# A change to a kernel

A Trainium2 kernel in raw Bass. Each change is traced through the code before it is run; then its result is given, and at the end why.

## The inputs

From the reference program:

~~~python
kernel_name = 'mk_flamingo_gated_d1_seqx_r4_4848b8'
~~~

The reference program's inputs, by name, type and shape:

~~~text
x: float32 [16, 112, 512]
ctx_2048: float32 [16, 375, 512]
mask_BxS2_ik0: int32 [16, 375]
g_xattn: float32 [1]
g_ffn: float32 [1]
L0_xattn_Wq: float32 [512, 512]
L0_xattn_bq: float32 [512]
L0_xattn_Wk: float32 [512, 512]
L0_xattn_bk: float32 [512]
L0_xattn_Wv: float32 [512, 512]
L0_xattn_bv: float32 [512]
L0_xattn_Wo: float32 [512, 512]
L0_xattn_bo: float32 [512]
L0_xattn_ln_gamma: float32 [512]
L0_xattn_ln_beta: float32 [512]
L0_xattn_residual_scale: float32 []
L0_ffn_lut: float32 [16]
L0_ffn_gate_idx: int32 [1376, 512]
L0_ffn_up_idx: int32 [1376, 512]
L0_ffn_down_idx: int32 [512, 1376]
~~~

## The kernel

This version passes the check below. Parts that the changes do not touch are left out, as marked.

~~~python
from contextlib import ExitStack
import concourse.bass as bass
from concourse import mybir
B, S, T, H, NH = 16, 112, 375, 512, 16
INTER = 1376
P = 128
HD = H // NH
KT = H // P
HG = P // HD
NG = NH // HG
TT = 3
TP = T // TT
TE = T + 1
ROWS = B * S
CB = 4
NC = B // CB
CH = CB * S
GC = HG * S
JT = -(-INTER // P)
JW = [min(P, INTER - j * P) for j in range(JT)]
JCOL = [j * (2 * KT * P + H) for j in range(JT)]
WCOLS = JCOL[-1] + 2 * KT * JW[-1] + H
LATE = 2
LATE_COL = JCOL[JT - LATE]
LB = 2
LP = LATE_COL // (B * LB)
LW = LB * LP
assert LW * B == LATE_COL
LATE_PIECES = [(n, LATE_COL + n * LP, min(LP, WCOLS - LATE_COL - n * LP)) for n in range(-(-(WCOLS - LATE_COL) // LP))]
LUT = 16
NPAIR = LUT // 2
MASK_BITS = 14
EPS_LN = 1e-5
EPS_PROBS = 1e-8
SCORE_SCALE = HD ** -0.5
CLIP_HI = float(2.718281828459045 ** 50.0)
CLIP_LO = float(2.718281828459045 ** -50.0)
RES_MAX = 0.3
def flamingo_kernel(nc, ins, out_t):
    fp32, fp32r, bf16 = mybir.dt.float32, mybir.dt.float32r, mybir.dt.bfloat16
    i32, u16 = mybir.dt.int32, mybir.dt.uint16
    ALU = mybir.AluOpType
    ACT = mybir.ActivationFunctionType
    def need(engine, sem, value):
        if isinstance(value, int) and value <= 0:
            return
        assert isinstance(value, int) or value.min_val > 0
        engine.wait_ge(sem, value)
    def need_apart(engine, sem, value):
        need(engine, sem, value)
        engine.nop(nofuse=True)
    q_dram = nc.dram_tensor("q_parts", (P, 2, NG, ROWS), fp32, kind="Internal").ap()
    w_dram = nc.dram_tensor("w_parts", (P, 2, WCOLS), fp32, kind="Internal").ap()
    xn_dram = nc.dram_tensor("xn_parts", (P, 2, KT, ROWS), fp32, kind="Internal").ap()
    x1_dram = nc.dram_tensor("x1_rows_t", (P, KT, ROWS), fp32, kind="Internal").ap()
    top = ExitStack()
    with top:
        def sb(stack, name, shape, dt=fp32):
            return stack.enter_context(nc.sbuf_tensor(name, shape, dt))
        def ps(stack, name, shape, dt=fp32):
            return stack.enter_context(nc.psum_tensor(name, shape, dt))
        def sem(name):
            return top.enter_context(nc.semaphore(name))
# ... lines 64 to 71 left out
        gates = sb(top, "gates", [P, 2])
        tanh_g = sb(top, "tanh_g", [P, 2])
        res = sb(top, "res", [P, 2])
        att = ExitStack()
        wk = [sb(att, f"wk{i}", [P, KT, H], fp32r) for i in range(2)]
        wv = [sb(att, f"wv{i}", [P, KT, H], fp32r) for i in range(2)]
        wo = [sb(att, f"wo{i}", [P, KT, H], fp32r) for i in range(2)]
        bq = sb(att, "bq", [P, KT])
        bk = sb(att, "bk", [P, KT])
        bv = sb(att, "bv", [P, NG])
        bo = sb(att, "bo", [P, H])
        gamma = sb(att, "gamma", [P, H])
        beta = sb(att, "beta", [P, H])
        mask = sb(att, "mask", [TP, TT, B], i32)
        prob_cap = sb(att, "prob_cap", [TP, TT, B])
        idx = sb(att, "idx", [P, LW], i32)
        bit0 = sb(att, "bit0", [P, LW], u16)
        pair_id = sb(att, "pair_id", [P, LW], u16)
        pair_mask = sb(att, "pair_mask", [P, NPAIR, LW], u16)
        w_val = [sb(att, f"w_val{i}", [P, LP]) for i in range(2)]
        w_hi = [sb(att, f"w_hi{i}", [P, LP], fp32r) for i in range(2)]
        w_lo = [sb(att, f"w_lo{i}", [P, LP], fp32r) for i in range(2)]
        pre = ExitStack()
        stage = [sb(pre, f"stage{i}", [P, KT, H]) for i in range(2)]
        wq = [sb(pre, f"wq{i}", [P, KT, H], fp32r) for i in range(2)]
# ... lines 97 to 103 left out
        qneg = sb(pre, "qneg", [S, CB])
        bv_p = [sb(pre, f"bv_p{i}", [P, KT, S], fp32r) for i in range(2)]
        q_out = sb(pre, "q_out", [P, 2, 2, CH], fp32r)
        c_const = sem("c_const")
        c_mask = sem("c_mask")
        c_w = [sem(f"c_w{i}") for i in range(2)]
        c_x = [sem(f"c_x{i}") for i in range(2)]
# ... lines 111 to 138 left out
        w_stored = [sem(f"w_stored{i}") for i in range(2)]
        def lookup_masks(dve, r, n, width):
            need(dve, pair_done, NPAIR * n)
            low = idx[:].bitcast(u16)[:, 0:2 * width:2]
            nc.vector.tensor_scalar(bit0[:, 0:width], low, 1, None, ALU.bitwise_and).then_inc(bits_done, 1)
            nc.vector.tensor_scalar(pair_id[:, 0:width], low, MASK_BITS, None, ALU.bitwise_and).then_inc(bits_done, 1)
            need(dve, picked, 7 * n)
            dve.wait_ge(bits_done, 2 * r + 2)
            for j in range(1, NPAIR):
                nc.vector.tensor_scalar(pair_mask[:, j, 0:width], pair_id[:, 0:width], float(2 * j), None,
                                        ALU.is_equal).then_inc(masks_done, 1)
        def lookup_pair(act, r, n, k, width, j):
            part = slice(k * LP, k * LP + width)
# ... lines 152 to 160 left out
        def lookup_pick(dve, r, n, k, width, j):
            if j == 1 and k == 0:
                dve.wait_ge(masks_done, 7 * (r + 1))
            if j > 1:
                dve.wait_ge(picked, 7 * n + j - 1)
            need_apart(dve, pair_done, NPAIR * n + j + 1)
            nc.vector.copy_predicated(w_val[k][:, 0:width], pair_mask[:, j, k * LP:k * LP + width],
                                      pair_ps[(k + j) % 2][:, 0:width]).then_inc(picked, 1)
        def lookup_hi(act, r, n, k, width):
            act.wait_ge(picked, 7 * (n + 1))
            need(act, w_stored[k], 32 * r)
            nc.scalar.activation(w_hi[k][:, 0:width], w_val[k][:, 0:width], ACT.Copy).then_inc(w_hi_done, 1)
        def lookup_lo(pool, n, k, width):
            pool.wait_ge(w_hi_done, n + 1)
            nc.gpsimd.tensor_tensor(w_lo[k][:, 0:width], w_val[k][:, 0:width], w_hi[k][:, 0:width],
                                    ALU.subtract).then_inc(w_lo_done, 1)
        def lookup_store(sp, n, k, width, col):
            sp.wait_ge(w_lo_done, n + 1)
            sp.dma_start(w_dram[:, 0, bass.ds(col, width)], w_hi[k][:, 0:width].bitcast(fp32))\
                .then_inc(w_stored[k], 16)
            sp.dma_start(w_dram[:, 1, bass.ds(col, width)], w_lo[k][:, 0:width].bitcast(fp32))\
                .then_inc(w_stored[k], 16)
        N_CONST = 11
        hs_banks = score_ps + pv_ps
        with nc.Block() as block:
            @block.sync
            def _(sp):
                sp.dma_start(xq[0][:], ins["x4"][0]).then_inc(c_x[0], 16)
                sp.dma_start(stage[0][:], ins["wq"]).then_inc(c_w[0], 16)
                sp.dma_start(xq[1][:], ins["x4"][1]).then_inc(c_x[1], 16)
                for tile, name in ((bq, "bq"), (bk, "bk"), (bv, "bv"), (bo, "bo"), (gamma, "gamma"), (beta, "beta"),
                                   (lut, "lut")):
                    sp.dma_start(tile[:], ins[name]).then_inc(c_const, 16)
                sp.dma_start(gates[:, 0:1], ins["g_xattn"]).then_inc(c_const, 16)
                sp.dma_start(gates[:, 1:2], ins["g_ffn"]).then_inc(c_const, 16)
                sp.dma_start(res[:, 0:1], ins["res"]).then_inc(c_const, 16)
                sp.dma_start(mask[:], ins["mask"]).then_inc(c_const, 16)
                sp.dma_start(stage[1][:], ins["wk"]).then_inc(c_w[1], 16)
                sp.wait_ge(wq_lo, 1)
                sp.dma_start(stage[0][:], ins["wv"]).then_inc(c_w[0], 16)
                sp.wait_ge(hs_done, CB)
                sp.dma_start(xq[0][:], ins["x4"][2]).then_inc(c_x[0], 16)
                for c in range(NC):
                    for m in range(KT):
                        sp.wait_ge(q_lo, KT * c + m + 1)
                        sp.dma_start(q_dram[:, :, m, bass.ds(c * CH, CH)], q_out[:, m % 2, :, :].bitcast(fp32))\
                            .then_inc(q_stored[m % 2], 16)
                        if m == 2 and c == 0:
                            sp.wait_ge(w_lo_pool, 1)
                            sp.dma_start(stage[1][:], ins["wo"]).then_inc(c_w[1], 16)
                        if m == 3 and c == 0:
                            sp.wait_ge(hs_done, 2 * CB)
                            sp.dma_start(xq[1][:], ins["x4"][3]).then_inc(c_x[1], 16)
                for i in range(2):
                    sp.wait_ge(q_stored[i], 16 * NC * KT // 2)
            @block.gpsimd
            def _(pool):
                nc.gpsimd.memset(ident[:], 0.0).then_inc(c_ident, 1)
                nc.gpsimd.memset(neg_half[:], -0.5).then_inc(neg_half_set, 1)
                pool.wait_ge(c_ident, 1)
                nc.gpsimd.affine_select(out=ident[:], in_=ident[:], compare_op=ALU.not_equal, fill=1.0, base=0,
                                        pattern=[[-1, P]], channel_multiplier=1).then_inc(c_ident, 1)
                pool.wait_ge(neg_half_set, 1)
                def normalise(c):
                    pool.wait_ge(q_stats, 2 * CB * (c + 1))
                    nc.gpsimd.tensor_scalar(qvar[:], qmv[:, :, 1], EPS_LN, 1.0, ALU.add, ALU.mult).then_inc(q_pool, 1)
                    nc.gpsimd.tensor_scalar(qneg[:], qmv[:, :, 0], -1.0, 0.0, ALU.mult, ALU.add).then_inc(q_pool, 1)
                    pool.wait_ge(q_pool, 2 * (c + 1))
                    nc.gpsimd.tensor_tensor(qrstd[:], qvar[:], neg_half[0:S, :], ALU.pow).then_inc(q_rstd, 1)
                    pool.wait_ge(q_rstd, c + 1)
                    need(pool, hs_tr, KT * c)
                    for i in range(CB):
                        nc.gpsimd.tensor_scalar(hs[:, i, :], xq[c % 2][:, i, :], qneg[:, i:i + 1], qrstd[:, i:i + 1],
                                                ALU.add, ALU.mult).then_inc(hs_done, 1)
                def split_lo(i, dst):
                    pool.wait_ge(wsplit_hi, i + 1)
                    nc.gpsimd.tensor_tensor(dst[1][:], stage[i % 2][:], dst[0][:], ALU.subtract).then_inc(w_lo_pool, 1)
                normalise(0)
                normalise(1)
                split_lo(1, wk)
                normalise(2)
                split_lo(2, wv)
                normalise(3)
                split_lo(3, wo)
            @block.scalar
            def _(act):
                def split_hi(i, dst):
                    act.wait_ge(c_w[i % 2], 16 * (i // 2 + 1))
                    nc.scalar.activation(dst[0][:], stage[i % 2][:], ACT.Copy).then_inc(wsplit_hi, 1)
                def hs_high(c):
                    for k in range(KT):
                        act.wait_ge(hs_tr, KT * c + k + 1)
                        if k == 0:
                            need(act, q_mm, KT * (c - 1))
                        nc.scalar.activation(hs_t[c % 2][0][:, k, :], hs_banks[k][:, 0:CH], ACT.Copy).then_inc(hs_hi, 1)
                split_hi(0, wq)
                act.wait_ge(c_const, 16 * N_CONST)
                nc.scalar.activation(tanh_g[:], gates[:], ACT.Tanh).then_inc(tanh_done, 1)
                nc.scalar.activation(bv_p[0][:], bv[:].unsqueeze(2).broadcast_to([P, KT, S]), ACT.Copy).then_inc(bv_split, 1)
                hs_high(0)
                split_hi(1, wk)
                for c in range(NC):
                    for m in range(KT):
                        if m == 2 and c + 1 < NC:
                            hs_high(c + 1)
                        act.wait_ge(q_mm, KT * c + m + 1)
                        need(act, q_stored[m % 2], 16 * ((KT * c + m) // 2))
                        nc.scalar.activation(q_out[:, m % 2, 0, :], work[m % 2][:, 0:CH], ACT.Identity,
                                             bias=bq[:, m:m + 1]).then_inc(q_hi, 1)
                    if c < 2:
                        split_hi(c + 2, (wv, wo)[c])
            @block.vector
            def _(dve):
                def stats(c):
                    dve.wait_ge(c_x[c % 2], 16 * (c // 2 + 1))
                    for i in range(CB):
                        nc.vector.bn_stats(qstats[:, i, :], xq[c % 2][:, i, :]).then_inc(q_stats, 1)
                    dve.wait_ge(q_stats, 2 * CB * c + CB)
                    need(dve, hs_done, CB * c)
                    for i in range(CB):
                        nc.vector.bn_aggr(qmv[:, i, :], qstats[:, i, :]).then_inc(q_stats, 1)
                def hs_low(c):
                    for k in range(KT):
                        dve.wait_ge(hs_hi, KT * c + k + 1)
                        nc.vector.tensor_tensor(hs_t[c % 2][1][:, k, :], hs_banks[k][:, 0:CH], hs_t[c % 2][0][:, k, :],
                                                ALU.subtract).then_inc(hs_lo, 1)
                stats(0)
                dve.wait_ge(wsplit_hi, 1)
                nc.vector.tensor_tensor(wq[1][:], stage[0][:], wq[0][:], ALU.subtract).then_inc(wq_lo, 1)
                hs_low(0)
                stats(1)
                dve.wait_ge(c_const, 16 * N_CONST)
                nc.vector.tensor_tensor(lut_step[:], lut[:, 1:LUT:2], lut[:, 0:LUT:2], ALU.subtract).then_inc(consts_done, 1)
                nc.vector.tensor_scalar(res[:, 0:1], res[:, 0:1], 0.0, RES_MAX, ALU.max, ALU.min).then_inc(cap_done, 1)
                dve.wait_ge(tanh_done, 1)
                nc.vector.tensor_scalar(gamma[:], gamma[:], tanh_g[:, 0:1], None, ALU.mult).then_inc(cap_done, 1)
                nc.vector.tensor_scalar(beta[:], beta[:], tanh_g[:, 0:1], None, ALU.mult).then_inc(cap_done, 1)
                dve.wait_ge(cap_done, 1)
                nc.vector.tensor_tensor(res[:, 1:2], res[:, 0:1], res[:, 0:1], ALU.mult).then_inc(cap_done, 1)
                nc.vector.tensor_scalar(prob_cap[:], mask[:], 0.5, CLIP_HI, ALU.is_gt, ALU.mult).then_inc(cap_done, 1)
                dve.wait_ge(cap_done, 5)
                nc.vector.tensor_scalar(prob_cap[:], prob_cap[:], CLIP_LO, None, ALU.max).then_inc(cap_done, 1)
                dve.wait_ge(bv_split, 1)
                nc.vector.tensor_tensor(bv_p[1][:], bv[:].unsqueeze(2).broadcast_to([P, KT, S]), bv_p[0][:], ALU.subtract)\
                    .then_inc(bv_split, 1)
                for c in range(NC):
                    for m in range(KT):
                        if m == 2 and c + 1 < NC:
                            hs_low(c + 1)
                        dve.wait_ge(q_hi, KT * c + m + 1)
                        nc.vector.scalar_tensor_tensor(q_out[:, m % 2, 1, :], work[m % 2][:, 0:CH], bq[:, m:m + 1],
                                                       q_out[:, m % 2, 0, :], ALU.add, ALU.subtract).then_inc(q_lo, 1)
                        if m == 2 and c + 2 < NC:
                            stats(c + 2)
                dve.wait_ge(bo_mm, 1)
                nc.vector.tensor_tensor(bo[0:S, :], work[0][0:S, :], bo[0:S, :], ALU.add).then_inc(cap_done, 1)
            @block.tensor
            def _(pe):
                def transposes(c):
                    pe.wait_ge(hs_done, CB * (c + 1))
                    need(pe, hs_lo, KT * c)
                    for k in range(KT):
                        for i in range(CB):
                            mm = nc.tensor.transpose(hs_banks[k][:, i * S:(i + 1) * S], hs[:, i, k * P:(k + 1) * P],
                                                     ident[0:S, 0:S])
                        mm.then_inc(hs_tr, 1)
                pe.wait_ge(c_ident, 2)
                transposes(0)
                pe.wait_ge(wq_lo, 1)
                for c in range(NC):
                    pe.wait_ge(hs_lo, KT * (c + 1))
                    for m in range(KT):
                        if m == 2 and c + 1 < NC:
                            transposes(c + 1)
                        need(pe, q_lo, KT * c + m - 1)
                        for n, (a, b) in enumerate(((0, 0), (0, 1), (1, 0))):
                            for k in range(KT):
                                mm = nc.tensor.matmul(work[m % 2][:, 0:CH], wq[a][:, k, m * P:(m + 1) * P],
                                                      hs_t[c % 2][b][:, k, :], start=(n == 0 and k == 0),
                                                      stop=(n == 2 and k == KT - 1))
                        mm.then_inc(q_mm, 1)
                pe.wait_ge(w_lo_pool, 3)
                pe.wait_ge(bv_split, 2)
                pe.wait_ge(q_lo, KT * NC - 1)
                for n, (a, b) in enumerate(((0, 0), (0, 1), (1, 0))):
                    for k in range(KT):
                        mm = nc.tensor.matmul(work[0][0:S, :], bv_p[a][:, k, :], wo[b][:, k, :],
                                              start=(n == 0 and k == 0), stop=(n == 2 and k == KT - 1))
                mm.then_inc(bo_mm, 1)
        pre.close()
        ctx_in = sb(att, "ctx_in", [P, KT, T])
        ctx_t = [[sb(att, f"ctx_t{s}{i}", [P, KT, TE], fp32r) for i in range(2)] for s in range(2)]
        k_t = [[sb(att, f"k_t{s}{i}", [P, NG, TE], fp32r) for i in range(2)] for s in range(2)]
        val = [sb(att, f"val{s}", [TP, TT, NH // 2, 3, HD]) for s in range(2)]
        q_blk = sb(att, "q_blk", [P, 2, NG, GC], fp32r)
# ... lines 356 to 366 left out
        rs_b = sb(att, "rs_b", [S, 6])
        xn_p = sb(att, "xn_p", [P, 2, KT, S], fp32r)
        x1_t = sb(att, "x1_t", [P, KT, S])
        ctx_loaded = sem("ctx_loaded")
        q_loaded = sem("q_loaded")
        x_loaded = [sem(f"x_loaded{i}") for i in range(2)]
        idx_loaded = sem("idx_loaded")
        zeroed = sem("zeroed")
        ctx_hi = sem("ctx_hi")
        ctx_lo = sem("ctx_lo")
        k_mm = sem("k_mm")
        k_hi = sem("k_hi")
        k_lo = sem("k_lo")
        v_mm = sem("v_mm")
# ... lines 381 to 398 left out
        rows_stored = sem("rows_stored")
# ... lines 400 to 402 left out
        LN = 7
        LNP = 7
        def live(b):
            return not isinstance(b, int) or 0 <= b < B
        def all_iterations(engine, iteration):
            for b in range(-1, 3):
                iteration(b, b % 2)
            with engine.Fori(3, B - 4, 2) as i:
                iteration(i, 1)
                iteration(i + 1, 0)
            for b in range(B - 3, B + 2):
                iteration(b, b % 2)
        with nc.Block() as block:
# ... lines 416 to 531 left out
            def _(act):
                def split_ctx(n, s):
                    act.wait_ge(ctx_loaded, 16 * (n + 1))
                    need(act, v_mm, TT * (n - 1))
                    nc.scalar.activation(ctx_t[s][0][:, :, 0:T], ctx_in[:], ACT.Copy).then_inc(ctx_hi, 1)
# ... lines 537 to 583 left out
                    def look():
                        if live(b):
                            lookup_pair(act, *next(steps))
# ... lines 587 to 589 left out
                    def va(t):
                        if live(b + 1):
                            value(b + 1, 1 - s, t)
# ... lines 593 to 615 left out
                    if live(b):
                        lookup_hi(act, b, LB * b, 0, LP)
                    look(); look(); va(2)
                split_ctx(0, 0)
                all_iterations(act, iteration)
            @block.vector
            def _(dve):
                for s in range(2):
                    for i in range(2):
                        nc.vector.memset(ctx_t[s][i][:, :, T:TE].bitcast(fp32), 0.0).then_inc(zeroed, 1)
                for s in range(2):
                    nc.vector.memset(val[s][:, :, :, 1, :], 1.0).then_inc(zeroed, 1)
                nc.vector.memset(q_blk[:].bitcast(fp32), 0.0).then_inc(zeroed, 1)
                def clip(b, g, t):
                    dve.wait_ge(exp_done, TT * (NG * b + g) + t + 1)
                    p_ = prob[g % 2][:, t, :]
                    nc.vector.tensor_scalar(p_, p_, CLIP_LO, prob_cap[:, t, bass.ds(b, 1)], ALU.max, ALU.min)\
                        .then_inc(clip_done, 1)
# ... lines 634 to 688 left out
                    def look():
                        if live(b):
                            lookup_pick(dve, *next(steps))
                    def lns(b, *ks):
                        if live(b):
                            for k in ks:
                                ln(b, k)
# ... lines 696 to 715 left out
            def _(pool):
                def split_ctx(n, s):
                    pool.wait_ge(ctx_hi, n + 1)
                    nc.gpsimd.tensor_tensor(ctx_t[s][1][:, :, 0:T], ctx_in[:], ctx_t[s][0][:, :, 0:T], ALU.subtract)\
                        .then_inc(ctx_lo, 1)
# ... lines 721 to 727 left out
                def ln(b, k):
# ... lines 729 to 752 left out
                    else:
                        pool.wait_ge(ln_pool, done + 6)
                        nc.gpsimd.tensor_tensor(rs_b[:, 4:5], rs_b[:, 3:4], neg_half[0:S, 0:1], ALU.pow)\
                            .then_inc(ln_pool, 1)
                def iteration(b, s):
                    def lns(b, *ks):
                        if live(b):
                            for k in ks:
                                ln(b, k)
# ... lines 762 to 770 left out
                    if live(b):
                        lookup_lo(pool, LB * b, 0, LP)
                    lns(b - 1, 0, 1, 2)
                split_ctx(0, 0)
                all_iterations(pool, iteration)
            @block.sync
            def _(sp):
                def load_ctx(n):
                    need(sp, ctx_lo, n)
                    sp.dma_start(ctx_in[:], ins["ctx"][n]).then_inc(ctx_loaded, 16)
                def load_q(b):
                    need(sp, scores_done, TT * NG * b)
                    for j in range(HG):
                        sp.dma_start(q_blk[j * HD:(j + 1) * HD, :, :, j * S:(j + 1) * S].bitcast(fp32),
                                     q_dram[j * HD:(j + 1) * HD, :, :, bass.ds(b * S, S)]).then_inc(q_loaded, 16)
                def load_x(b, s):
                    need(sp, xb_done, b - 1)
                    sp.dma_start(xr[s][:], ins["x"][bass.ds(b * S, S), :]).then_inc(x_loaded[s], 16)
                def load_idx(b):
                    sp.wait_ge(bits_done, 2 * (b))
                    sp.dma_start(idx[:], ins["idx"][:, bass.ds(b * LW, LW)]).then_inc(idx_loaded, 16)
                def store_rows(b):
                    sp.wait_ge(xn_lo, b + 1)
                    sp.dma_start(xn_dram[:, :, :, bass.ds(b * S, S)].rearrange("p a k s -> p (a k) s"),
                                 xn_p[:].rearrange("p a k s -> p (a k) s").bitcast(fp32)).then_inc(rows_stored, 16)
                    sp.wait_ge(x1_copied, b + 1)
                    sp.dma_start(x1_dram[:, :, bass.ds(b * S, S)], x1_t[:]).then_inc(rows_stored, 16)
                def iteration(b, s):
                    if live(b + 3):
                        load_ctx(b + 3)
                    if live(b - 1):
                        lookup_store(sp, LB * (b - 1) + 1, 1, LP, (b - 1) * LW + LP)
                    if live(b + 1) and live(b):
                        load_idx(b + 1)
                        load_q(b + 1)
                        load_x(b + 1, 1 - s)
                    if live(b - 2):
                        store_rows(b - 2)
                    if live(b):
                        lookup_store(sp, LB * b, 0, LP, b * LW)
                load_ctx(0)
                sp.wait_ge(zeroed, 7)
                load_q(0)
                load_idx(0)
                load_x(0, 0)
                load_ctx(1)
                all_iterations(sp, iteration)
                for k in range(LB):
                    sp.wait_ge(w_stored[k], 32 * (B))
                sp.wait_ge(rows_stored, 32 * B)
        att.close()
        ffn = ExitStack()
        wf = [sb(ffn, f"wf{i}", [P, WCOLS], fp32r) for i in range(2)]
        xf = [sb(ffn, f"xf{s}", [P, 2, KT, CH], fp32r) for s in range(2)]
        x1f = sb(ffn, "x1f", [P, 2, KT, CH])
        silu = [sb(ffn, f"silu{s}", [P, CH]) for s in range(2)]
        hid = [sb(ffn, f"hid{s}", [P, CH]) for s in range(2)]
        hid_p = [[sb(ffn, f"hid_p{s}{i}", [P, CH], fp32r) for i in range(2)] for s in range(2)]
        idx2 = [sb(ffn, f"idx2{i}", [P, LP], i32) for i in range(2)]
        bit0_2 = sb(ffn, "bit0_2", [P, LP], u16)
        pair_id2 = sb(ffn, "pair_id2", [P, LP], u16)
        pair_mask2 = sb(ffn, "pair_mask2", [P, NPAIR - 1, LP], u16)
        pair_val = [sb(ffn, f"pair_val{i}", [P, LP]) for i in range(2)]
        w_val2 = sb(ffn, "w_val2", [P, LP])
        wf_loaded = [sem(f"wf_loaded{j}") for j in range(JT - LATE)]
        xf_loaded = [sem(f"xf_loaded{s}") for s in range(2)]
        gate_mm = sem("gate_mm")
        up_mm = sem("up_mm")
        silu_done = sem("silu_done")
        late_idx = [sem(f"late_idx{i}") for i in range(2)]
        late_bits = sem("late_bits")
        late_masks = sem("late_masks")
        late_pair = sem("late_pair")
        late_picked = sem("late_picked")
        late_hi = sem("late_hi")
        late_lo = sem("late_lo")
# ... lines 847 to 855 left out
        PARTS = ((0, 0), (0, 1), (1, 0))
        LATE_RATE = 4
        FREE = 2
        def gate_w(a, j, k):
            return wf[a][:, JCOL[j] + k * JW[j]:JCOL[j] + (k + 1) * JW[j]]
        def up_w(a, j, k):
            return wf[a][:, JCOL[j] + (KT + k) * JW[j]:JCOL[j] + (KT + k + 1) * JW[j]]
        def down_w(a, j, m):
            at = JCOL[j] + 2 * KT * JW[j] + m * P
            return wf[a][0:JW[j], at:at + P]
        with nc.Block() as block:
            @block.sync
            def _(sp):
                def load_rows(c, s):
                    sp.dma_start(xf[s][:].rearrange("p a k s -> p (a k) s").bitcast(fp32),
                                 xn_dram[:, :, :, bass.ds(c * CH, CH)].rearrange("p a k s -> p (a k) s"))\
                        .then_inc(xf_loaded[s], 16)
                    sp.dma_start(x1f[:, s, :, :], x1_dram[:, :, bass.ds(c * CH, CH)]).then_inc(xf_loaded[s], 16)
                def load_idx(n, col, width):
                    sp.dma_start(idx2[n % 2][:, 0:width], ins["idx"][:, col:col + width]).then_inc(late_idx[n % 2], 16)
                load_rows(0, 0)
                for piece in LATE_PIECES[:2]:
                    load_idx(*piece)
                for j in range(JT - LATE):
                    end = JCOL[j + 1]
                    for a in range(2):
                        sp.dma_start(wf[a][:, JCOL[j]:end].bitcast(fp32), w_dram[:, a, JCOL[j]:end]).then_inc(wf_loaded[j], 16)
                    if j == 1:
                        load_rows(1, 1)
                for n, col, width in LATE_PIECES[2:]:
                    sp.wait_ge(late_bits, 2 * (n - 1))
                    load_idx(n, col, width)
                for c in range(NC):
                    s = c % 2
                    sp.wait_ge(y_done, KT * (c + 2))
                    sp.dma_start(out_t[:, :, c * CH:(c + 1) * CH].rearrange("k p s -> p k s"), x1f[:, s, :, :])\
                        .then_inc(y_stored[s], 16)
                    if c + 2 < NC:
                        sp.wait_ge(y_stored[s], 16 * (c // 2 + 1))
                        load_rows(c + 2, s)
                for s in range(2):
                    sp.wait_ge(y_stored[s], 16 * NC // 2)
            @block.tensor
            def _(pe):
                def up_units(c, s, j):
                    w = JW[j]
                    if j == 0:
                        pe.wait_ge(xf_loaded[s], 16 * (c + 2 - s))
                    if j < JT - LATE:
                        pe.wait_ge(wf_loaded[j], 32)
                    else:
                        end = JCOL[j + 1] if j + 1 < JT else WCOLS
                        pe.wait_ge(late_lo, -(-(end - LATE_COL) // LP))
                    for name, bank, wts, n_of, free, at in (
                            ("gate", gate_ps, gate_w, gate_mm, silu_done, JT * c + j - (j > 0) + FREE),
                            ("up", up_ps, up_w, up_mm, hid_done, JT * c + j - (j > 0) + FREE)):
                        pe.wait_ge(free, at)
                        for n, (a, b) in enumerate(PARTS):
                            for k in range(KT):
                                mm = nc.tensor.matmul(bank[j % 2][0:w, 0:CH], wts(a, j, k), xf[s][:, b, k, :],
                                                      start=(n == 0 and k == 0), stop=(n == 2 and k == KT - 1))
                        mm.then_inc(n_of, 1)
                def down_units(c, s, j):
                    w = JW[j]
                    pe.wait_ge(hid_lo, JT * c + j + 1 + FREE)
                    if j == 0:
                        pe.wait_ge(y_done, KT * (c + 1))
                    for m in range(KT):
                        for n, (a, b) in enumerate(PARTS):
                            mm = nc.tensor.matmul(acc[m][:, 0:CH], down_w(a, j, m), hid_p[j % 2][b][0:w, :],
                                                  start=(j == 0 and n == 0), stop=(j == JT - 1 and n == 2))
                    mm.then_inc(down_mm, 1)
                def chunk(c, s):
                    for j in range(JT):
                        up_units(c, s, j)
                        if j > 0:
                            down_units(c, s, j - 1)
                    down_units(c, s, JT - 1)
                pe.sem_inc(down_mm, FREE)
                with pe.Fori(0, NC - 1, 2) as c:
                    chunk(c, 0)
                    chunk(c + 1, 1)
            @block.scalar
            def _(act):
                def silu_of(c, j):
                    w = JW[j]
                    act.wait_ge(gate_mm, JT * c + j + 1)
                    act.wait_ge(hid_done, JT * c + j - (j > 0) + FREE)
                    nc.scalar.activation(silu[j % 2][0:w, :], gate_ps[j % 2][0:w, 0:CH], ACT.Silu).then_inc(silu_done, 1)
                def high_of(c, j):
                    w = JW[j]
                    act.wait_ge(hid_done, JT * c + j + 1 + FREE)
                    act.wait_ge(down_mm, JT * c + j - (j > 0) + FREE)
                    nc.scalar.activation(hid_p[j % 2][0][0:w, :], hid[j % 2][0:w, :], ACT.Copy).then_inc(hid_hi, 1)
                def late_steps():
                    for n, col, width in LATE_PIECES:
                        for j in range(NPAIR):
                            if j == 0:
                                act.wait_ge(late_bits, 2 * n + 1)
                                need(act, late_lo, n)
                                out = w_val2
                            else:
                                need(act, late_picked, 7 * n + j - 2 - (j == 1))
                                out = pair_val[j % 2]
                            nc.scalar.activation(out[:, 0:width], bit0_2[:, 0:width], ACT.Identity,
                                                 scale=lut_step[:, j:j + 1], bias=lut[:, 2 * j:2 * j + 1])\
                                .then_inc(late_pair, 1)
                            yield
                        act.wait_ge(late_picked, 7 * (n + 1))
                        nc.scalar.activation(wf[0][:, col:col + width], w_val2[:, 0:width], ACT.Copy).then_inc(late_hi, 1)
                        yield
                act.sem_inc(silu_done, FREE)
                late = late_steps()
                for j in range(JT):
                    for _ in range(LATE_RATE):
                        next(late, None)
                    silu_of(0, j)
                    for _ in range(LATE_RATE):
                        next(late, None)
                    high_of(0, j)
                with act.Fori(1, NC, 1) as c:
                    for j in range(JT):
                        silu_of(c, j)
                        high_of(c, j)
            @block.vector
            def _(dve):
                def late_steps():
                    for n, col, width in LATE_PIECES:
                        dve.wait_ge(late_idx[n % 2], 16 * (n // 2 + 1))
                        need(dve, late_pair, NPAIR * n)
                        low = idx2[n % 2][:].bitcast(u16)[:, 0:2 * width:2]
                        nc.vector.tensor_scalar(bit0_2[:, 0:width], low, 1, None, ALU.bitwise_and).then_inc(late_bits, 1)
                        nc.vector.tensor_scalar(pair_id2[:, 0:width], low, MASK_BITS, None, ALU.bitwise_and)\
                            .then_inc(late_bits, 1)
                        yield
                        dve.wait_ge(late_bits, 2 * n + 2)
                        for j in range(1, NPAIR):
                            nc.vector.tensor_scalar(pair_mask2[:, j - 1, 0:width], pair_id2[:, 0:width], float(2 * j),
                                                    None, ALU.is_equal).then_inc(late_masks, 1)
                        yield
                        dve.wait_ge(late_masks, 7 * (n + 1))
                        for j in range(1, NPAIR):
                            if j > 1:
                                dve.wait_ge(late_picked, 7 * n + j - 1)
                            dve.wait_ge(late_pair, NPAIR * n + j + 1)
                            nc.vector.copy_predicated(w_val2[:, 0:width], pair_mask2[:, j - 1, 0:width],
                                                      pair_val[j % 2][:, 0:width]).then_inc(late_picked, 1)
                            yield
                def hidden(c, j):
                    w = JW[j]
                    dve.wait_ge(silu_done, JT * c + j + 1 + FREE)
                    dve.wait_ge(up_mm, JT * c + j + 1)
                    dve.wait_ge(hid_lo, JT * c + j - (j > 0) + FREE)
                    nc.vector.tensor_tensor(hid[j % 2][0:w, :], silu[j % 2][0:w, :], up_ps[j % 2][0:w, 0:CH],
                                            ALU.mult).then_inc(hid_done, 1)
# ... lines 1011 to 1015 left out
                def output(c, s):
                    dve.wait_ge(down_mm, JT * (c + 1) + FREE)
                    for m in range(KT):
                        nc.vector.scalar_tensor_tensor(x1f[:, s, m, :], acc[m][:, 0:CH], tanh_g[:, 1:2],
                                                       x1f[:, s, m, :], ALU.mult, ALU.add).then_inc(y_done, 1)
                dve.sem_inc(hid_done, FREE)
                dve.sem_inc(hid_lo, FREE)
# ... lines 1023 to 1038 left out
            def _(pool):
                for n, col, width in LATE_PIECES:
                    pool.wait_ge(late_hi, n + 1)
                    nc.gpsimd.tensor_tensor(wf[1][:, col:col + width], w_val2[:, 0:width], wf[0][:, col:col + width],
                                            ALU.subtract).then_inc(late_lo, 1)
        ffn.close()
def kernel(**inputs):
    import numpy as np
# ... lines 1047 to 1052 left out
    def rows(v):
        return np.ascontiguousarray(np.broadcast_to(v.reshape(1, -1), (P, v.size)))
# ... lines 1055 to 1089 left out
    ins = {n: nc.dram_tensor(f"in_{n}", v.shape, mb.dt.from_np(v.dtype), kind="ExternalInput").ap()
           for n, v in arrays.items()}
    out_t = nc.dram_tensor("out_t", (KT, P, ROWS), mb.dt.float32, kind="ExternalOutput").ap()
# ... lines 1093 to 1097 left out
~~~

## The check

Each version is built for the chip and then run in the instruction-level simulator with its race detector on. The run must end, and the outputs must be finite and agree with the reference within bounds. A version can fail by a data race, a semaphore race, a deadlock, NaN or inf, wrong values, a read of memory that it has not written, or a refusal by the build. The simulator fills memory that was never written with NaN and refuses most reads of bytes that still belong to an earlier tile.

## Change 1, to the kernel above

~~~diff
--- before.py
+++ after.py
@@ -72,10 +72,19 @@
         gates = sb(top, "gates", [P, 2])
         tanh_g = sb(top, "tanh_g", [P, 2])
         res = sb(top, "res", [P, 2])
+        CT = KT * TE
+        ROW_COLS = 2 * KT * CH
+        TILE = JCOL[1]
+        early = sb(top, "early", [P, max(4 * CT, ROW_COLS + 2 * TILE)], fp32r)
+        ctx_t = [[early[:, (2 * s + i) * CT:(2 * s + i + 1) * CT].rearrange("p (k t) -> p k t", k=KT)
+                  for i in range(2)] for s in range(2)]
+        xf0 = early[:, 0:ROW_COLS]
+        w_first = [early[:, ROW_COLS + a * TILE:ROW_COLS + (a + 1) * TILE] for a in range(2)]
         att = ExitStack()
         wk = [sb(att, f"wk{i}", [P, KT, H], fp32r) for i in range(2)]
         wv = [sb(att, f"wv{i}", [P, KT, H], fp32r) for i in range(2)]
         wo = [sb(att, f"wo{i}", [P, KT, H], fp32r) for i in range(2)]
+        ctx_in = sb(att, "ctx_in", [P, KT, T])
         bq = sb(att, "bq", [P, KT])
         bk = sb(att, "bk", [P, KT])
         bv = sb(att, "bv", [P, NG])
@@ -84,13 +93,6 @@
         beta = sb(att, "beta", [P, H])
         mask = sb(att, "mask", [TP, TT, B], i32)
         prob_cap = sb(att, "prob_cap", [TP, TT, B])
-        idx = sb(att, "idx", [P, LW], i32)
-        bit0 = sb(att, "bit0", [P, LW], u16)
-        pair_id = sb(att, "pair_id", [P, LW], u16)
-        pair_mask = sb(att, "pair_mask", [P, NPAIR, LW], u16)
-        w_val = [sb(att, f"w_val{i}", [P, LP]) for i in range(2)]
-        w_hi = [sb(att, f"w_hi{i}", [P, LP], fp32r) for i in range(2)]
-        w_lo = [sb(att, f"w_lo{i}", [P, LP], fp32r) for i in range(2)]
         pre = ExitStack()
         stage = [sb(pre, f"stage{i}", [P, KT, H]) for i in range(2)]
         wq = [sb(pre, f"wq{i}", [P, KT, H], fp32r) for i in range(2)]
@@ -104,6 +106,12 @@
         qneg = sb(pre, "qneg", [S, CB])
         bv_p = [sb(pre, f"bv_p{i}", [P, KT, S], fp32r) for i in range(2)]
         q_out = sb(pre, "q_out", [P, 2, 2, CH], fp32r)
+        ctx_loaded = sem("ctx_loaded")
+        zeroed = sem("zeroed")
+        ctx_hi = sem("ctx_hi")
+        ctx_lo = sem("ctx_lo")
+        xf_loaded = [sem(f"xf_loaded{s}") for s in range(2)]
+        wf_loaded = [sem(f"wf_loaded{j}") for j in range(JT - LATE)]
         c_const = sem("c_const")
         c_mask = sem("c_mask")
         c_w = [sem(f"c_w{i}") for i in range(2)]
@@ -145,7 +153,7 @@
             need(dve, picked, 7 * n)
             dve.wait_ge(bits_done, 2 * r + 2)
             for j in range(1, NPAIR):
-                nc.vector.tensor_scalar(pair_mask[:, j, 0:width], pair_id[:, 0:width], float(2 * j), None,
+                nc.vector.tensor_scalar(pair_mask[:, j - 1, 0:width], pair_id[:, 0:width], float(2 * j), None,
                                         ALU.is_equal).then_inc(masks_done, 1)
         def lookup_pair(act, r, n, k, width, j):
             part = slice(k * LP, k * LP + width)
@@ -164,7 +172,7 @@
             if j > 1:
                 dve.wait_ge(picked, 7 * n + j - 1)
             need_apart(dve, pair_done, NPAIR * n + j + 1)
-            nc.vector.copy_predicated(w_val[k][:, 0:width], pair_mask[:, j, k * LP:k * LP + width],
+            nc.vector.copy_predicated(w_val[k][:, 0:width], pair_mask[:, j - 1, k * LP:k * LP + width],
                                       pair_ps[(k + j) % 2][:, 0:width]).then_inc(picked, 1)
         def lookup_hi(act, r, n, k, width):
             act.wait_ge(picked, 7 * (n + 1))
@@ -200,6 +208,7 @@
                 sp.dma_start(stage[0][:], ins["wv"]).then_inc(c_w[0], 16)
                 sp.wait_ge(hs_done, CB)
                 sp.dma_start(xq[0][:], ins["x4"][2]).then_inc(c_x[0], 16)
+                sp.dma_start(ctx_in[:], ins["ctx"][0]).then_inc(ctx_loaded, 16)
                 for c in range(NC):
                     for m in range(KT):
                         sp.wait_ge(q_lo, KT * c + m + 1)
@@ -242,6 +251,9 @@
                 split_lo(2, wv)
                 normalise(3)
                 split_lo(3, wo)
+                pool.wait_ge(ctx_hi, 1)
+                nc.gpsimd.tensor_tensor(ctx_t[0][1][:, :, 0:T], ctx_in[:], ctx_t[0][0][:, :, 0:T], ALU.subtract)\
+                    .then_inc(ctx_lo, 1)
             @block.scalar
             def _(act):
                 def split_hi(i, dst):
@@ -269,6 +281,9 @@
                                              bias=bq[:, m:m + 1]).then_inc(q_hi, 1)
                     if c < 2:
                         split_hi(c + 2, (wv, wo)[c])
+                    if c == 2:
+                        act.wait_ge(ctx_loaded, 16)
+                        nc.scalar.activation(ctx_t[0][0][:, :, 0:T], ctx_in[:], ACT.Copy).then_inc(ctx_hi, 1)
             @block.vector
             def _(dve):
                 def stats(c):
@@ -284,6 +299,9 @@
                         dve.wait_ge(hs_hi, KT * c + k + 1)
                         nc.vector.tensor_tensor(hs_t[c % 2][1][:, k, :], hs_banks[k][:, 0:CH], hs_t[c % 2][0][:, k, :],
                                                 ALU.subtract).then_inc(hs_lo, 1)
+                for s in range(2):
+                    for i in range(2):
+                        nc.vector.memset(ctx_t[s][i][:, :, T:TE].bitcast(fp32), 0.0).then_inc(zeroed, 1)
                 stats(0)
                 dve.wait_ge(wsplit_hi, 1)
                 nc.vector.tensor_tensor(wq[1][:], stage[0][:], wq[0][:], ALU.subtract).then_inc(wq_lo, 1)
@@ -348,8 +366,13 @@
                                               start=(n == 0 and k == 0), stop=(n == 2 and k == KT - 1))
                 mm.then_inc(bo_mm, 1)
         pre.close()
-        ctx_in = sb(att, "ctx_in", [P, KT, T])
-        ctx_t = [[sb(att, f"ctx_t{s}{i}", [P, KT, TE], fp32r) for i in range(2)] for s in range(2)]
+        idx = sb(att, "idx", [P, LW], i32)
+        bit0 = sb(att, "bit0", [P, LW], u16)
+        pair_id = sb(att, "pair_id", [P, LW], u16)
+        pair_mask = sb(att, "pair_mask", [P, NPAIR - 1, LW], u16)
+        w_val = [sb(att, f"w_val{i}", [P, LP]) for i in range(2)]
+        w_hi = [sb(att, f"w_hi{i}", [P, LP], fp32r) for i in range(2)]
+        w_lo = [sb(att, f"w_lo{i}", [P, LP], fp32r) for i in range(2)]
         k_t = [[sb(att, f"k_t{s}{i}", [P, NG, TE], fp32r) for i in range(2)] for s in range(2)]
         val = [sb(att, f"val{s}", [TP, TT, NH // 2, 3, HD]) for s in range(2)]
         q_blk = sb(att, "q_blk", [P, 2, NG, GC], fp32r)
@@ -367,13 +390,9 @@
         rs_b = sb(att, "rs_b", [S, 6])
         xn_p = sb(att, "xn_p", [P, 2, KT, S], fp32r)
         x1_t = sb(att, "x1_t", [P, KT, S])
-        ctx_loaded = sem("ctx_loaded")
         q_loaded = sem("q_loaded")
         x_loaded = [sem(f"x_loaded{i}") for i in range(2)]
         idx_loaded = sem("idx_loaded")
-        zeroed = sem("zeroed")
-        ctx_hi = sem("ctx_hi")
-        ctx_lo = sem("ctx_lo")
         k_mm = sem("k_mm")
         k_hi = sem("k_hi")
         k_lo = sem("k_lo")
@@ -616,13 +635,9 @@
                     if live(b):
                         lookup_hi(act, b, LB * b, 0, LP)
                     look(); look(); va(2)
-                split_ctx(0, 0)
                 all_iterations(act, iteration)
             @block.vector
             def _(dve):
-                for s in range(2):
-                    for i in range(2):
-                        nc.vector.memset(ctx_t[s][i][:, :, T:TE].bitcast(fp32), 0.0).then_inc(zeroed, 1)
                 for s in range(2):
                     nc.vector.memset(val[s][:, :, :, 1, :], 1.0).then_inc(zeroed, 1)
                 nc.vector.memset(q_blk[:].bitcast(fp32), 0.0).then_inc(zeroed, 1)
@@ -771,7 +786,6 @@
                     if live(b):
                         lookup_lo(pool, LB * b, 0, LP)
                     lns(b - 1, 0, 1, 2)
-                split_ctx(0, 0)
                 all_iterations(pool, iteration)
             @block.sync
             def _(sp):
@@ -804,40 +818,47 @@
                         load_idx(b + 1)
                         load_q(b + 1)
                         load_x(b + 1, 1 - s)
+                    if isinstance(b, int) and b == B - 1:
+                        sp.wait_ge(v_mm, TT * B)
+                        sp.wait_ge(rows_stored, 32 * (B - 4))
+                        sp.dma_start(xf0.rearrange("p (a s) -> p a s", s=CH).bitcast(fp32),
+                                     xn_dram[:, :, :, 0:CH].rearrange("p a k s -> p (a k) s")).then_inc(xf_loaded[0], 16)
+                        for k in range(LB):
+                            sp.wait_ge(w_stored[k], 32 * (B - 2))
+                        for a in range(2):
+                            sp.dma_start(w_first[a].bitcast(fp32), w_dram[:, a, 0:TILE]).then_inc(wf_loaded[0], 16)
                     if live(b - 2):
                         store_rows(b - 2)
                     if live(b):
                         lookup_store(sp, LB * b, 0, LP, b * LW)
-                load_ctx(0)
+                load_ctx(1)
                 sp.wait_ge(zeroed, 7)
                 load_q(0)
                 load_idx(0)
                 load_x(0, 0)
-                load_ctx(1)
                 all_iterations(sp, iteration)
                 for k in range(LB):
                     sp.wait_ge(w_stored[k], 32 * (B))
                 sp.wait_ge(rows_stored, 32 * B)
         att.close()
         ffn = ExitStack()
-        wf = [sb(ffn, f"wf{i}", [P, WCOLS], fp32r) for i in range(2)]
-        xf = [sb(ffn, f"xf{s}", [P, 2, KT, CH], fp32r) for s in range(2)]
+        wf = [sb(ffn, f"wf{i}", [P, WCOLS - TILE], fp32r) for i in range(2)]
+        xf = [xf0.rearrange("p (a k s) -> p a k s", a=2, k=KT), sb(ffn, "xf1", [P, 2, KT, CH], fp32r)[:]]
         x1f = sb(ffn, "x1f", [P, 2, KT, CH])
+        idx2 = x1f[:].rearrange("p a k s -> p (a k s)")[:, 0:WCOLS - LATE_COL].bitcast(i32)
         silu = [sb(ffn, f"silu{s}", [P, CH]) for s in range(2)]
         hid = [sb(ffn, f"hid{s}", [P, CH]) for s in range(2)]
         hid_p = [[sb(ffn, f"hid_p{s}{i}", [P, CH], fp32r) for i in range(2)] for s in range(2)]
-        idx2 = [sb(ffn, f"idx2{i}", [P, LP], i32) for i in range(2)]
         bit0_2 = sb(ffn, "bit0_2", [P, LP], u16)
         pair_id2 = sb(ffn, "pair_id2", [P, LP], u16)
         pair_mask2 = sb(ffn, "pair_mask2", [P, NPAIR - 1, LP], u16)
         pair_val = [sb(ffn, f"pair_val{i}", [P, LP]) for i in range(2)]
         w_val2 = sb(ffn, "w_val2", [P, LP])
-        wf_loaded = [sem(f"wf_loaded{j}") for j in range(JT - LATE)]
-        xf_loaded = [sem(f"xf_loaded{s}") for s in range(2)]
+        x1f_loaded = [sem(f"x1f_loaded{s}") for s in range(2)]
         gate_mm = sem("gate_mm")
         up_mm = sem("up_mm")
         silu_done = sem("silu_done")
-        late_idx = [sem(f"late_idx{i}") for i in range(2)]
+        late_idx = sem("late_idx")
         late_bits = sem("late_bits")
         late_masks = sem("late_masks")
         late_pair = sem("late_pair")
@@ -856,43 +877,43 @@
         PARTS = ((0, 0), (0, 1), (1, 0))
         LATE_RATE = 4
         FREE = 2
+        def wf_cols(a, at, end):
+            return w_first[a][:, at:end] if end <= TILE else wf[a][:, at - TILE:end - TILE]
         def gate_w(a, j, k):
-            return wf[a][:, JCOL[j] + k * JW[j]:JCOL[j] + (k + 1) * JW[j]]
+            return wf_cols(a, JCOL[j] + k * JW[j], JCOL[j] + (k + 1) * JW[j])
         def up_w(a, j, k):
-            return wf[a][:, JCOL[j] + (KT + k) * JW[j]:JCOL[j] + (KT + k + 1) * JW[j]]
+            return wf_cols(a, JCOL[j] + (KT + k) * JW[j], JCOL[j] + (KT + k + 1) * JW[j])
         def down_w(a, j, m):
             at = JCOL[j] + 2 * KT * JW[j] + m * P
-            return wf[a][0:JW[j], at:at + P]
+            return wf_cols(a, at, at + P)[0:JW[j], :]
         with nc.Block() as block:
             @block.sync
             def _(sp):
-                def load_rows(c, s):
-                    sp.dma_start(xf[s][:].rearrange("p a k s -> p (a k) s").bitcast(fp32),
+                def load_xn(c, s):
+                    sp.dma_start(xf[s].rearrange("p a k s -> p (a k) s").bitcast(fp32),
                                  xn_dram[:, :, :, bass.ds(c * CH, CH)].rearrange("p a k s -> p (a k) s"))\
                         .then_inc(xf_loaded[s], 16)
-                    sp.dma_start(x1f[:, s, :, :], x1_dram[:, :, bass.ds(c * CH, CH)]).then_inc(xf_loaded[s], 16)
-                def load_idx(n, col, width):
-                    sp.dma_start(idx2[n % 2][:, 0:width], ins["idx"][:, col:col + width]).then_inc(late_idx[n % 2], 16)
-                load_rows(0, 0)
-                for piece in LATE_PIECES[:2]:
-                    load_idx(*piece)
-                for j in range(JT - LATE):
-                    end = JCOL[j + 1]
+                def load_x1(c, s):
+                    sp.dma_start(x1f[:, s, :, :], x1_dram[:, :, bass.ds(c * CH, CH)]).then_inc(x1f_loaded[s], 16)
+                for j in range(1, JT - LATE):
                     for a in range(2):
-                        sp.dma_start(wf[a][:, JCOL[j]:end].bitcast(fp32), w_dram[:, a, JCOL[j]:end]).then_inc(wf_loaded[j], 16)
+                        sp.dma_start(wf_cols(a, JCOL[j], JCOL[j + 1]).bitcast(fp32), w_dram[:, a, JCOL[j]:JCOL[j + 1]])\
+                            .then_inc(wf_loaded[j], 16)
                     if j == 1:
-                        load_rows(1, 1)
-                for n, col, width in LATE_PIECES[2:]:
-                    sp.wait_ge(late_bits, 2 * (n - 1))
-                    load_idx(n, col, width)
+                        sp.dma_start(idx2, ins["idx"][:, LATE_COL:WCOLS]).then_inc(late_idx, 16)
+                load_xn(1, 1)
+                sp.wait_ge(late_bits, 2 * len(LATE_PIECES))
+                load_x1(0, 0)
+                load_x1(1, 1)
                 for c in range(NC):
                     s = c % 2
                     sp.wait_ge(y_done, KT * (c + 2))
                     sp.dma_start(out_t[:, :, c * CH:(c + 1) * CH].rearrange("k p s -> p k s"), x1f[:, s, :, :])\
                         .then_inc(y_stored[s], 16)
                     if c + 2 < NC:
+                        load_xn(c + 2, s)
                         sp.wait_ge(y_stored[s], 16 * (c // 2 + 1))
-                        load_rows(c + 2, s)
+                        load_x1(c + 2, s)
                 for s in range(2):
                     sp.wait_ge(y_stored[s], 16 * NC // 2)
             @block.tensor
@@ -900,7 +921,7 @@
                 def up_units(c, s, j):
                     w = JW[j]
                     if j == 0:
-                        pe.wait_ge(xf_loaded[s], 16 * (c + 2 - s))
+                        pe.wait_ge(xf_loaded[s], 8 * (c + 2 - s))
                     if j < JT - LATE:
                         pe.wait_ge(wf_loaded[j], 32)
                     else:
@@ -920,6 +941,8 @@
                     pe.wait_ge(hid_lo, JT * c + j + 1 + FREE)
                     if j == 0:
                         pe.wait_ge(y_done, KT * (c + 1))
+                    if j == JT - 1:
+                        pe.wait_ge(x1f_loaded[s], 8 * (c + 2 - s))
                     for m in range(KT):
                         for n, (a, b) in enumerate(PARTS):
                             mm = nc.tensor.matmul(acc[m][:, 0:CH], down_w(a, j, m), hid_p[j % 2][b][0:w, :],
@@ -962,7 +985,7 @@
                                 .then_inc(late_pair, 1)
                             yield
                         act.wait_ge(late_picked, 7 * (n + 1))
-                        nc.scalar.activation(wf[0][:, col:col + width], w_val2[:, 0:width], ACT.Copy).then_inc(late_hi, 1)
+                        nc.scalar.activation(wf_cols(0, col, col + width), w_val2[:, 0:width], ACT.Copy).then_inc(late_hi, 1)
                         yield
                 act.sem_inc(silu_done, FREE)
                 late = late_steps()
@@ -981,9 +1004,10 @@
             def _(dve):
                 def late_steps():
                     for n, col, width in LATE_PIECES:
-                        dve.wait_ge(late_idx[n % 2], 16 * (n // 2 + 1))
+                        dve.wait_ge(late_idx, 16)
                         need(dve, late_pair, NPAIR * n)
-                        low = idx2[n % 2][:].bitcast(u16)[:, 0:2 * width:2]
+                        at = col - LATE_COL
+                        low = idx2.bitcast(u16)[:, 2 * at:2 * (at + width):2]
                         nc.vector.tensor_scalar(bit0_2[:, 0:width], low, 1, None, ALU.bitwise_and).then_inc(late_bits, 1)
                         nc.vector.tensor_scalar(pair_id2[:, 0:width], low, MASK_BITS, None, ALU.bitwise_and)\
                             .then_inc(late_bits, 1)
@@ -1039,8 +1063,8 @@
             def _(pool):
                 for n, col, width in LATE_PIECES:
                     pool.wait_ge(late_hi, n + 1)
-                    nc.gpsimd.tensor_tensor(wf[1][:, col:col + width], w_val2[:, 0:width], wf[0][:, col:col + width],
-                                            ALU.subtract).then_inc(late_lo, 1)
+                    nc.gpsimd.tensor_tensor(wf_cols(1, col, col + width), w_val2[:, 0:width],
+                                            wf_cols(0, col, col + width), ALU.subtract).then_inc(late_lo, 1)
         ffn.close()
 def kernel(**inputs):
     import numpy as np
~~~

### Trace

**Step 1. Hunks in order.**
- Top: new `early`, an fp32r tensor. `ctx_t`, `xf0` and `w_first` become views of it. `ctx_in` moves ahead of `pre`; `idx`, `bit0`, `pair_id`, `pair_mask`, `w_val`, `w_hi`, `w_lo` move behind it.
- Semaphores `ctx_loaded`, `zeroed`, `ctx_hi`, `ctx_lo`, `xf_loaded`, `wf_loaded` are created earlier.
- `pair_mask` is indexed `j - 1` and has 7 planes.
- Block 1: load of context 0 on sp, its split on scalar and gpsimd, four memsets on vector.
- Block 2: those pieces removed. At b = 15 sp loads `xf0` and `w_first`.
- Block 3: `wf` loses TILE columns, `idx2` becomes a view of `x1f`, `late_idx` is one semaphore, row loading is split into `load_xn` and `load_x1`, and PE waits change.

**Step 2. Sizes of the views.** KT = 4, TE = 376, so CT = 1504 and 4·CT = 6016. CH = 448, so ROW_COLS = 3584. TILE = 8·128 + 512 = 1536, so `early` has max(6016, 6656) = 6656 columns, 26,624 bytes. `ctx_t[1][1]` ends at 6016 and `w_first[1]` at 6656, so all views are inside. JT = 11, JW[10] = 96, WCOLS = 16640, LATE_COL = 13824, LP = 432, seven late pieces with the last 224 wide. Each view splits the free dimension only.

**Step 3. Space.** FFN drops two `idx2` buffers (3,456 bytes); `early` equals exactly the removed `xf[0]` plus two TILE pieces, 14,336 + 12,288. In att, `early` exceeds the four old `ctx_t` (24,064) by 2,560 bytes, and `pair_mask` gives back 1,728, so growth is 832 bytes; part of the total is left out. In pre the visible buffers come to about 185 KB, against about 208 KiB usable by the Trainium skill's SBUF page. No overflow is shown.

**Step 4. Does context 0 arrive and split correctly?** sp issues `ctx_in` after `hs_done >= CB`. Scalar at c == 2 runs `act.wait_ge(ctx_loaded, 16)`, the only increment so far. Gpsimd waits `ctx_hi >= 1`, subtracts, and sets `ctx_lo` to 1. The vector memsets touch column 375 of each k only; the split touches 0:375. The bytes are disjoint. On gpsimd the new wait follows `split_lo(3, wo)`, whose input comes from scalar's c == 1, so the order of waits has no cycle.

**Step 5. Block 2 start.** `load_ctx(1)` needs `ctx_lo >= 1`, met in block 1, so `ctx_in` is free. `zeroed` gets 4 in block 1 and 2 + 1 in block 2, total 7, matching `sp.wait_ge(zeroed, 7)`. `split_ctx(1)` waits `ctx_loaded` 32, which only the second load completes. The removed `split_ctx(0, 0)` carried waits on 16 and 1, now in block 1. Counts for n = 2 remain 48 and `v_mm` 3.

**Step 6. May `early` be overwritten at b = 15 while keys still read it?** sp waits `v_mm >= 48`, all value products for 16 contexts. Key matmuls also read `ctx_t`; their code is left out. The passing `split_ctx` line `need(act, v_mm, TT * (n - 1))` is the only printed guard before overwriting a context slot, and PE matmuls complete in program order, so the final v count covers keys issued ahead of it. Gpsimd reads precede the `ctx_lo` on which the products depend. Nothing printed reads `ctx_t` later.

**Step 7. Can that wait deadlock sp?** Scalar calls `value(b + 1, ...)` during iteration b, so value products for 15 belong to iteration 14. sp at b = 15 has already issued context 15 (at b = 12), `store_rows(12)` and the k = 0 store of 14. The postponed `store_rows(13)` serves a later row batch. No printed line in iteration 14 needs it; the PE iteration is left out.

**Step 8. Can `rows_stored >= 384` be met by the wrong DMAs?** Thirteen batches are issued by then, 416. The load reads rows 0..447, batches 0 to 3. Batch 12 can be issued only after `xn_lo >= 13`, and `xn_p` has one buffer, so its rewriting must follow the earlier store; that wait is in left-out code. If it is 32·12, the 384 was reached before batch 12 could add. No printed line contradicts that.

**Step 9. The same question for `w_stored[k] >= 448`.** Fifteen batches are issued on each k, 480. `lookup_hi` has `need(act, w_stored[k], 32 * r)`, which for r = 14 is 448, before `w_hi` is rewritten. The store waits `w_lo_done`, which follows. So 448 was full before the batch-14 stores began. Columns 0:1536 lie in batches 0 and 1 (864 columns each), and both are stored.

**Step 10. Weight indexing.** For j = 0 all ranges end at or before 1536 and go to `w_first`; the last `down_w` ends exactly at 1536. For j = 1 the start is 1536, giving `wf` column 0. Late column 16640 gives 15104, the width of `wf`. `wf_loaded[0]` gets 32 from block 2 and the block 3 loop starts at 1, so every `wf_loaded[j]` reaches 32 once.

**Step 11. `idx2` over `x1f`.** It takes 2816 of 3584 columns. One DMA brings it; vector waits `late_idx >= 16`. The last slice starts at 2592 and ends at u16 index 5632, in bounds. `load_x1` overwrites after `late_bits >= 14`: seven pieces, two increments each, attached to the very instructions that read `low`. The reuse is ordered.

**Step 12. New row waits.** `xf_loaded[0]`: 16 for c = 0, 32 for c = 2; `8 * (c + 2 - s)` gives 16 and 32. For s = 1, c = 1 and 3 give 16 and 32. `x1f_loaded` counts alike. PE waits on it ahead of the last down unit, whose `down_mm` is what `output` waits for, so vector reads `x1f` after the load. PE reaches that wait only after `late_lo` 7, hence after all late bits, so sp is already released.

**Step 13. Reload.** `load_xn(c + 2, s)` follows `y_done >= KT * (c + 2)`, which follows the last down unit of chunk c and thus all its reads of `xf[s]`. `load_x1` also waits for `y_stored[s]`. Both are closed.

**Step 14. Remaining operands.** `pair_mask` planes are written and read as j − 1, 0 to 6. The moved lookup tensors are created before block 2 calls the functions that use them. Gpsimd gets no PSUM operand, and DMA views keep equal element sizes.

**Step 15. Weighing.** No fault follows from printed lines. The riskiest access is the b = 15 DMA into `early`; `sp.wait_ge(v_mm, TT * B)` closes it. Residual doubt sits in left-out PE order, the left-out `xn_p` guard and the att space total. The forecast is a pass.

Verdict before the run: it passes the check (chance of passing: 82 in 100).

### Result

The version passed the check.

## Why change 1 passed

A near version deadlocked:

~~~text
DeadlockException: Deadlock detected!
simulate(): machine quiescent with 34 timeline(s) still parked — deadlock:
  core 0 I-5790: parked on SemWait { wait: SyncWait { sync_type: semaphore, id: 186, ant_name: Some("late_bits"), wait_mode: sem_ge_imm, wait_value: Some(14), wait_reg: None }, receive_overhead_ns: 0 }
  core 0 I-5888: parked on SemWait { wait: SyncWait { sync_type: semaphore, id: 180, ant_name: Some("x1f_loaded0"), wait_mode: sem_ge_reg, wait_value: None, wait_reg: Some("PE_tmp_5818") }, receive_overhead_ns: 29 }
[cut]
~~~

From that version to this one:

~~~diff
--- before.py
+++ after.py
@@ -942,4 +942,5 @@
                     if j == 0:
                         pe.wait_ge(y_done, KT * (c + 1))
+                    if j == JT - 1:
                         pe.wait_ge(x1f_loaded[s], 8 * (c + 2 - s))
                     for m in range(KT):
~~~

The most fragile place is the load of `x1f`. `idx2` now lies in its bytes, so sp holds `load_x1(0, 0)` behind `sp.wait_ge(late_bits, 2 * len(LATE_PIECES))`, which is 14. PE must therefore not wait for `x1f_loaded` before the late pieces can finish.

In the near version the wait stood under `j == 0`, so PE stopped in `down_units(0, 0, 0)` after `up_units` for j = 0 and 1, with `gate_mm` at 2. Scalar runs 4 late steps before each `silu_of` and 4 after, so it reaches `silu_of(0, 2)`, which needs `gate_mm` 3, after 20 steps. At nine steps a piece, `late_pair` is 18. Vector's piece 3 needs `late_pair` 24, so `late_bits` cannot pass 6. The message shows both ends: I-5790 parked on `late_bits` 14 (likely sp), and I-5888 on `x1f_loaded0` with a PE register.

Under `if j == JT - 1:` PE has first passed `up_units` for j = 10, which waits `late_lo` 7, so all 14 `late_bits` have come. `output` reads `x1f` only after that unit's `down_mm`, so the read is still ordered. The rule is from the code: a wait may not precede, on its own queue, work that its increment depends on.

On a chip. No chip run of this version is shown, and a pass in the simulator leaves that open.

The trace in hindsight. Step 12 decided it: it says PE meets the new wait after `late_lo` 7, so sp is already released. That is the line the near version lacked.

Step 3 goes beyond the printed declarations in "visible buffers come to about 185 KB": the declarations printed up to the end of block 1 sum to 131,912 bytes, and the rest (`xq`, `hs`, `hs_t` among them) stands in left-out lines. Its other figures recount correctly, as do those of steps 2, 5 and 8 to 12.

Steps 6, 7 and 8 rested on left-out lines: PE's order, its iteration, and the guard on `xn_p`. The build settles the space; the run shows no deadlock and no race reported there.

To carry over. When a buffer is reused so that its load waits for earlier work, follow that work through every engine to the queue that waits for the load, and check that the new wait stands after whatever the work still needs from that queue.
